# A change to a kernel

A Trainium2 kernel in Tile for eight cores. Each change is traced through the code before it is run; then its result is given, and at the end why.

## The inputs

From the reference program:

~~~python
kernel_name = 'mk_conv_preact_d1_conv_nchw256_r2_33fb9d'
_drawn_inputs = setup_float32
def setup_float32(seed: int=0):
    np.random.seed(seed)
    _w = jnp.asarray
    def _rec_inputs():
        import jax
        import jax.numpy as jnp
        _gk = jax.random.key(0)
        x = -0.0003929 + 0.9999 * jax.random.normal(jax.random.fold_in(_gk, 1), (32, 128, 32, 32), jnp.float32)
        return x
    x = _rec_inputs()
    def _L0_conv_setup():
        import jax, jax.numpy as jnp
        import numpy as np
        KERNEL = 3
        PAD = KERNEL // 2
        def cal_wfft_ortho(weight, n, cout, cin):
            nf = n // 2 + 1
            vfft = jnp.fft.rfft2(weight, s=(n, n), norm='ortho')
            vfft = jnp.transpose(vfft, (2, 3, 0, 1))
            vH = jnp.conj(jnp.swapaxes(vfft, -1, -2))
            wfft = vH @ vfft
            perturb_ratio = 1e-05
            eps = jnp.mean(jnp.diagonal(wfft, axis1=-2, axis2=-1), axis=-1) * perturb_ratio
            m = wfft.shape[-1]
            wfft = wfft + eps[..., None, None] * jnp.eye(m, dtype=wfft.dtype)
            N = vfft.shape[-2]
            I = jnp.eye(N, dtype=wfft.dtype)
            ortho = I - 2.0 * (vfft @ jnp.linalg.solve(wfft, vH))
            ortho = ortho[:, :, :cout, :cin]
            return ortho.reshape(n * nf, cout, cin)
        key = jax.random.key(0)
        k1, k2, k3 = jax.random.split(key, 3)
        B, C, H = (32, 128, 32)
        x = jax.random.normal(k1, (B, C, H, H), dtype=jnp.float32)
        weight = jax.random.normal(k2, (C, C - 1, KERNEL, KERNEL), dtype=jnp.float32) * 0.05
        bias = jax.random.normal(k3, (C,), dtype=jnp.float32) * 0.01
        return {'x': x, 'weight': weight, 'bias': bias}
    _L0_conv_all = _L0_conv_setup()
    _L0_conv_in = {k: v for k, v in _L0_conv_all.items() if k in ('weight', 'bias')}
    del _L0_conv_all
    return {'x': x, 'L0_conv_weight': _L0_conv_in['weight'], 'L0_conv_bias': _L0_conv_in['bias']}
def setup_float32(seed=0):
    import zlib
    import numpy as np
    out = dict(_drawn_inputs(seed))
    spreads = {}
    factors = {}
    for name, (base, spread) in spreads.items():
        noise = np.random.default_rng([zlib.crc32(name.encode()), seed]).standard_normal(out[name].shape)
        drawn = base * np.exp(spread * noise) if base else spread * noise
        out[name] = jnp.asarray(drawn.astype(out[name].dtype))
    for name, factor in factors.items():
        out[name] = (out[name] * factor).astype(out[name].dtype)
    return out
def setup_inputs():
    return {k: jnp.asarray(v).astype(jnp.bfloat16) for k, v in setup_float32(0).items()}
~~~

## The kernel

This version passes the check below.

~~~python
import numpy as np
import ml_dtypes
import concourse.bass as bass
from concourse import mybir
from concourse.kernels.custom_comms.mesh import (
    tile_mesh_allgather_device,
    tile_mesh_alltoall_device,
)
F32 = mybir.dt.float32
BF = mybir.dt.bfloat16
OP = mybir.AluOpType
ACT = mybir.ActivationFunctionType
AX = mybir.AxisListType
NF = 34
NS = 19
G = 4
NL = NS * G
GROUPS = [list(range(8))]
def input_shard_spec():
    return {"x": (("core_a", "core_b", "hbm"), None, None, None)}
def _freqs():
    fr = []
    for kw in range(18):
        for kh in range(18 if kw in (0, 17) else NF):
            fr.append((kh, kw))
    return fr
def _tables():
    fr = _freqs()
    n = len(fr)
    e = np.arange(8 * NL)
    kh = np.array([fr[i % n][0] for i in e], np.float64)
    kw = np.array([fr[i % n][1] for i in e], np.float64)
    wt = np.where(np.isin(kh, (0, 17)) & np.isin(kw, (0, 17)), 1.0, 2.0)
    wt = np.where(e < n, wt, 0.0)
    h, w = np.meshgrid(np.arange(32) + 1, np.arange(32) + 1, indexing="ij")
    h, w = h.ravel(), w.ravel()
    ph = 2 * np.pi * (((kh[:, None] * h + kw[:, None] * w) % NF) / NF)
    fwd = np.stack([np.cos(ph), -np.sin(ph)], 1)
    fwd = fwd.reshape(8, NL, 2, 8, 128).transpose(4, 3, 0, 2, 1)
    inv = np.stack([np.sin(ph), np.cos(ph)], 1) * (2.0 * wt / (NF * NF))[:, None, None]
    inv = inv.reshape(8, NL, 2, 1024).transpose(1, 0, 2, 3)
    disp = [(0, 0)] + [(a, b) for a in range(-2, 3) for b in range(-2, 3) if a > 0 or (a == 0 and b > 0)]
    lane = np.zeros((8, 44, 128))
    epst = np.zeros((8, 13, NL))
    for r in range(8):
        for g in range(G):
            for s in range(32):
                f = r * NL + g * NS + (s if s < NS else 0)
                for i, (a, b) in enumerate(disp):
                    p = 2 * np.pi * ((kh[f] * a + kw[f] * b) % NF) / NF
                    lane[r, i, 32 * g + s] = np.cos(p)
                    if i:
                        lane[r, 32 + i - 1, 32 * g + s] = -np.sin(p)
                    if s < NS:
                        epst[r, i, g * NS + s] = np.cos(p)
    bf = ml_dtypes.bfloat16
    return (
        np.ascontiguousarray(fwd).astype(bf),
        np.ascontiguousarray(inv).astype(bf),
        lane.astype(np.float32),
        epst.astype(np.float32),
        disp,
    )
def kernel(tc, ins, outs):
    nc = tc.nc
    x, wgt, bias, out = ins["x"], ins["L0_conv_weight"], ins["L0_conv_bias"], outs[0]
    bf = ml_dtypes.bfloat16
    fwd_np, inv_np, lane_np, eps_np, disp = _tables()
    fwd_d = nc.inline_tensor(fwd_np, name="t_fwd")
    inv_d = nc.inline_tensor(inv_np, name="t_inv")
    lane_d = nc.inline_tensor(lane_np, name="t_lane")
    eps_d = nc.inline_tensor(eps_np, name="t_eps")
    id_f_d = nc.inline_tensor(np.eye(128, dtype=np.float32), name="t_idf")
    nid_d = nc.inline_tensor(-np.eye(128, dtype=np.float32), name="t_nid")
    id_b_d = nc.inline_tensor(np.eye(128).astype(bf), name="t_idb")
    grp_np = (np.arange(128)[:, None] // 4 == np.arange(128)[None, :] // 4).astype(np.float32) / 4
    grp_d = nc.inline_tensor(grp_np, name="t_grp")
    J = np.zeros((32, 32))
    J[:16, 16:] = -np.eye(16)
    J[16:, :16] = np.eye(16)
    JT = np.kron(np.eye(4), J.T).astype(np.float32)
    jt_d = nc.inline_tensor(JT, name="t_jt")
    eye16 = np.concatenate([np.eye(16), np.zeros((16, 16))], 0)
    eye_np = np.ascontiguousarray(np.broadcast_to(np.tile(eye16, (4, 1))[:, None, :], (128, NS, 16))).astype(bf)
    eye_d = nc.inline_tensor(eye_np, name="t_eye")
    c_dram = nc.dram_tensor("c_scr", [25, 128, 128], F32)
    g_dram = nc.dram_tensor("g_scr", [8, 16, 2, G, NS, 32], BF)
    u_dram = nc.dram_tensor("u_scr", [128, 4096], BF)
    pid = nc.sync.partition_id()
    off = {}
    cur = 0
    def lay(name, size):
        nonlocal cur
        off[name] = cur
        cur += (size + 31) // 32 * 32
    lay("Y0", NL * 112 * 4)
    lay("YS0", NL * 32 * 4)
    lay("YS1", NL * 32 * 4)
    lay("YSb0", NL * 32 * 2)
    lay("YSb1", NL * 32 * 2)
    lay("Z0", NL * 128 * 2)
    lay("MTbd", NS * 128 * 4)
    lay("AM", G * NS * 16 * 4)
    lay("MTb", NS * 128 * 2)
    lay("Mtmp", 48 * 32 * 4)
    lay("Gk", 8 * NS * 32 * 2)
    lay("C", 16 * 112 * 4)
    lay("W", 2 * 16 * 32 * 4)
    lay("MP", 16 * 4 * 16 * 4)
    lay("T0", 2 * 15 * 18 * 4)
    lay("T1", 2 * 15 * 18 * 4)
    lay("T2", 2 * 15 * 18 * 4)
    lay("P0", 2 * 64 * 4)
    lay("P1", 2 * 64 * 4)
    lay("Tt", NS * 160 * 2)
    lay("small", 640)
    lay("X", 60160)
    X = off["X"]
    with (
        tc.sbuf_pool(name="cst", bufs=1) as cst,
        tc.sbuf_pool(name="big", bufs=1) as pool,
        tc.psum_pool(name="pcr", bufs=4) as pcr,
        tc.psum_pool(name="pbg", bufs=2) as pbg,
    ):
        idb = cst.tile([128, 128], BF, name="idb")
        jt = cst.tile([128, 128], F32, name="jt")
        lane = cst.tile([44, 128], F32, name="lane")
        epst = cst.tile([13, NL], F32, name="epst")
        eps_f = cst.tile([NL, 1], F32, name="eps_f")
        eye = cst.tile([128, NS, 16], BF, name="eye")
        def t(name, shape, dt, o):
            return pool.tile(shape, dt, name=name, tag="%s_%d" % (name, o), offset=o)
        def pc(shape, dt=F32, name="pc"):
            return pcr.tile(shape, dt, name=name, tag="pc")
        def pb(shape, dt=F32, name="pb"):
            return pbg.tile(shape, dt, name=name, tag="pb")
        wn = t("wn", [128, 127, 9], BF, off["Y0"])
        nc.sync.dma_start(out=wn[:], in_=wgt[:, :, :, :].rearrange("i j a b -> i j (a b)"))
        nc.sync.dma_start(out=idb[:], in_=id_b_d[:, :])
        nc.scalar.dma_start(out=jt[:], in_=jt_d[:, :])
        nid = cst.tile([128, 128], F32, name="nid")
        nc.scalar.dma_start(out=nid[:], in_=nid_d[:, :])
        nidb = cst.tile([128, 128], BF, name="nidb")
        nc.vector.tensor_copy(nidb[:], nid[:])
        jtb = cst.tile([128, 128], BF, name="jtb")
        nc.vector.tensor_copy(jtb[:], jt[:])
        nc.scalar.dma_start(out=lane[:], in_=lane_d[bass.ds(pid, 1), :, :].rearrange("o d l -> (o d) l")) if False else nc.sync.dma_start(out=lane[:], in_=lane_d[bass.ds(pid, 1), :, :].rearrange("o d l -> (o d) l"))
        nc.sync.dma_start(out=epst[:], in_=eps_d[bass.ds(pid, 1), :, :].rearrange("o d l -> (o d) l"))
        wT = t("wT", [127, 9, 128], BF, off["Y0"] + 2304)
        wTn = t("wTn", [127, 9, 128], BF, off["Y0"] + 4608)
        for a in range(9):
            ps = pc([127, 128], BF)
            nc.tensor.transpose(ps[:], wn[:, :, a], idb[:])
            nc.vector.tensor_copy(wT[:, a, :], ps[:])
            nc.scalar.mul(wTn[:, a, :], ps[:], -1.0)
        SK = t("SK", [128, 25, 128], F32, off["Y0"] + 8192)
        taps = [(a, b) for a in range(3) for b in range(3)]
        def pairs(d):
            return [
                (taps.index(p), taps.index(q))
                for p in taps
                for q in taps
                if (p[0] - q[0], p[1] - q[1]) == d
            ]
        mats = []
        for i, d in enumerate(disp):
            pr = pairs(d)
            if i == 0:
                mats.append((0, [(p, q, 0) for p, q in pr]))
            else:
                mats.append((i, [(p, q, 0) for p, q in pr] + [(q, p, 0) for p, q in pr]))
        for i, d in enumerate(disp):
            if i:
                pr = pairs(d)
                mats.append((12 + i, [(p, q, 0) for p, q in pr] + [(q, p, 1) for p, q in pr]))
        for lo in range(0, 25, 8):
            grp = mats[lo : lo + 8]
            ps = pb([128, 8, 128])
            for n_, (slot, terms) in enumerate(grp):
                for j, (p, q, sg) in enumerate(terms):
                    nc.tensor.matmul(
                        ps[:, n_, :],
                        lhsT=(wTn if sg else wT)[:, p, :],
                        rhs=wT[:, q, :],
                        start=j == 0,
                        stop=j == len(terms) - 1,
                    )
            m = len(grp)
            if lo % 16 == 0:
                nc.scalar.copy(SK[:, lo : lo + m, :], ps[:, :m, :])
            else:
                nc.vector.tensor_copy(SK[:, lo : lo + m, :], ps[:, :m, :])
        idf = t("idf", [128, 128], F32, off["Y0"] + 8192 + 12800)
        nc.sync.dma_start(out=idf[:], in_=id_f_d[:, :])
        dtmp = t("dtmp", [128, 13, 128], F32, off["Y0"] + 8192 + 12800 + 512)
        dg = cst.tile([128, 13], F32, name="dg")
        ones = cst.tile([128, 128], F32, name="ones")
        nc.gpsimd.memset(ones[:], 1e-5 / 127.0)
        idb13 = idf[:].unsqueeze(1).to_broadcast([128, 13, 128])
        nc.vector.tensor_mul(dtmp[:], SK[:, 0:13, :], idb13)
        nc.vector.reduce_sum(dg[:], dtmp[:], axis=AX.X)
        trp = pc([128, 13])
        nc.tensor.matmul(trp[:], lhsT=ones[:], rhs=dg[:], start=True, stop=True)
        tr = cst.tile([128, 13], F32, name="tr")
        nc.vector.tensor_copy(tr[:], trp[:])
        nc.vector.tensor_mul(dtmp[:], idb13, tr[:].unsqueeze(2).to_broadcast([128, 13, 128]))
        nc.vector.tensor_add(SK[:, 0:13, :], SK[:, 0:13, :], dtmp[:])
        for k in range(8):
            nc.sync.dma_start(
                out=c_dram[:, 16 * k : 16 * k + 16, :].rearrange("d i j -> i d j"),
                in_=SK[16 * k : 16 * k + 16, :, :],
            )
        trc = pc([13, 1])
        nc.tensor.matmul(trc[:], lhsT=dg[:], rhs=ones[:, 0:1], start=True, stop=True)
        trs = cst.tile([13, 1], F32, name="trs")
        nc.vector.tensor_copy(trs[:], trc[:])
        epp = pc([NL, 1])
        nc.tensor.matmul(epp[:], lhsT=epst[:], rhs=trs[:], start=True, stop=True)
        nc.vector.tensor_copy(eps_f[:], epp[:])
        at_off = {
            0: X,
            1: X + 16384,
            2: X + 30720,
            3: X + 43008,
            4: X,
            5: X + 8192,
            6: X,
            7: X + 14336,
        }
        At, Ct = {}, {}
        def load_C(k):
            Jk = 128 - 16 * k
            Ct[k] = C = t("C", [44, 16, Jk], F32, off["C"] if k else off["YS0"])
            nc.sync.dma_start(
                out=C[0:13, :, :], in_=c_dram[0:13, 16 * k : 16 * k + 16, 16 * k : 128]
            )
            nc.sync.dma_start(
                out=C[32:44, :, :], in_=c_dram[13:25, 16 * k : 16 * k + 16, 16 * k : 128]
            )
            At[k] = t("At%d" % k, [128, Jk, 32], F32, at_off[k])
        def gen_A(k, j0):
            Jk = 128 - 16 * k
            if j0 >= Jk:
                return None
            C = Ct[k]
            jn = min(32, Jk - j0)
            ps = pb([128, 2, 16, 32], name="psa")
            nc.tensor.matmul(ps[:, 0, :, 0:jn], lhsT=lane[0:13, :], rhs=C[0:13, :, j0 : j0 + jn], start=True, stop=True)
            nc.tensor.matmul(ps[:, 1, :, 0:jn], lhsT=lane[32:44, :], rhs=C[32:44, :, j0 : j0 + jn], start=True, stop=True)
            nc.vector.transpose(
                At[k][:, j0 : j0 + jn, :],
                ps[:, :, :, 0:jn].rearrange("p c i j -> p j (c i)"),
            )
            return ps
        C0 = 2
        def leaf_w():
            W = t("W", [128, 2, 16, 32], F32, off["W"])
            nc.gpsimd.memset(W[:, :, :, 16:32], 0.0)
            nc.gpsimd.memset(W[:, 0, :, :].rearrange("p i j -> p (i j)")[:, 16:512:33], 1.0)
            return W
        def bc(v, n, w):
            return v.to_broadcast([128, 2, n, w])
        def leaf(k, W):
            dv = t("dv", [128, 16], F32, off["small"])
            for p in range(16):
                n = 15 - p
                if n == 0:
                    nc.vector.reciprocal(dv[:, p : p + 1], W[:, 0, p, p : p + 1])
                    break
                w = n + min(p + 1, C0)
                T0 = t("T0", [128, 2, n, w], F32, off["T0"])
                T1 = t("T1", [128, 2, n, w], F32, off["T1"])
                T2 = t("T2", [128, 2, n, w], F32, off["T2"])
                row = bc(W[:, :, p, p + 1 : p + 1 + w].unsqueeze(2), n, w)
                cr = bc(W[:, 0, p + 1 : 16, p].unsqueeze(1).unsqueeze(3), n, w)
                ci = bc(W[:, 1, p + 1 : 16, p].unsqueeze(1).unsqueeze(3), n, w)
                nc.vector.tensor_mul(T0[:], row, cr)
                nc.vector.tensor_mul(T1[:], row, ci)
                nc.vector.reciprocal(dv[:, p : p + 1], W[:, 0, p, p : p + 1])
                nc.vector.scalar_tensor_tensor(out=T2[:, 1], in0=T0[:, 1], scalar=-1.0, in1=T1[:, 0], op0=OP.mult, op1=OP.subtract)
                nc.vector.tensor_sub(T2[:, 0], T1[:, 1], T0[:, 0])
                for c in (1, 0):
                    sub = W[:, c, p + 1 : 16, p + 1 : p + 1 + w]
                    nc.vector.scalar_tensor_tensor(out=sub, in0=T2[:, c], scalar=dv[:, p : p + 1], in1=sub, op0=OP.mult, op1=OP.add)
                e = p + 1 - C0
                if e > 0:
                    rd = t("rd", [128, 2, e], F32, off["small"] + 256 + 128 * (p % 2))
                    nc.gpsimd.tensor_scalar_mul(rd[:], W[:, :, p, 16 + C0 : 17 + p], dv[:, p : p + 1])
                    P0 = t("P0", [128, 2, n, e], F32, off["P0"])
                    P1 = t("P1", [128, 2, n, e], F32, off["P1"])
                    er = bc(rd[:].unsqueeze(2), n, e)
                    nc.gpsimd.tensor_mul(P0[:], er, bc(W[:, 0, p + 1 : 16, p].unsqueeze(1).unsqueeze(3), n, e))
                    nc.gpsimd.tensor_mul(P1[:], er, bc(W[:, 1, p + 1 : 16, p].unsqueeze(1).unsqueeze(3), n, e))
                    sub = W[:, :, p + 1 : 16, 16 + C0 : 17 + p]
                    nc.gpsimd.tensor_sub(sub, sub, P0[:])
                    nc.gpsimd.tensor_add(sub[:, 0], sub[:, 0], P1[:, 1])
                    nc.gpsimd.tensor_sub(sub[:, 1], sub[:, 1], P1[:, 0])
            return dv
        def finish(k, W, dv):
            r = t("r", [128, 16], F32, off["small"] + 64)
            tt = t("tt", [128, 16], F32, off["small"] + 128)
            nc.scalar.activation(r[:], dv[:], ACT.Sqrt, scale=-1.0)
            rr = t("rr", [128, 16], F32, off["small"] + 192)
            nc.vector.reciprocal(rr[:], r[:])
            nc.vector.scalar_tensor_tensor(out=tt[:], in0=dv[:], scalar=-1.0, in1=rr[:], op0=OP.mult, op1=OP.mult)
            nc.vector.tensor_add(tt[:], tt[:], r[:])
            MP = t("MP", [128, 16, 4, 16], F32, off["MP"])
            tb = tt[:].unsqueeze(2).to_broadcast([128, 16, 16])
            Mtmp = t("Mtmp", [128, 48, 32], F32, off["Mtmp"])
            def plane(pl, c, sg, eng):
                eng.scalar_tensor_tensor(
                    out=MP[:, :, pl, :], in0=tb, scalar=sg, in1=W[:, c, :, 16:32], op0=OP.mult, op1=OP.mult
                )
            def tr(tcol, st):
                nc.vector.transpose(
                    Mtmp[:, 16 * tcol : 16 * tcol + 16, :],
                    MP[:, :, st : st + 2, :].rearrange("p i c j -> p i (c j)"),
                )
            plane(0, 1, 0.5, nc.vector)
            plane(1, 0, 0.5, nc.vector)
            nc.scalar.mul(MP[:, :, 2, :], MP[:, :, 0, :], -1.0)
            nc.gpsimd.tensor_scalar_mul(MP[:, :, 3, :], MP[:, :, 1, :], -1.0)
            tr(2, 0)
            tr(1, 1)
            tr(0, 2)
            return Mtmp
        MTbd = t("MTbd", [128, NS, G, 32], F32, off["MTbd"])
        MTb = t("MTb", [128, NS, G, 32], BF, off["MTb"])
        nc.gpsimd.memset(MTbd[:], 0.0)
        nc.gpsimd.memset(MTb[:], 0.0)
        AM = t("AM", [128, G, NS, 16], F32, off["AM"])
        nc.gpsimd.memset(AM[:], 0.0)
        def spread_M(Mtmp, dst):
            for g in range(G):
                src = Mtmp[32 * g : 32 * g + 32, 16:48, 0:NS].rearrange("p c s -> p s c")
                nc.scalar.copy(dst[32 * g : 32 * g + 32, :, g, :], src)
        Y, YS, YSb, Z = {}, {}, {}, {}
        def chunks(k):
            return [c for c in range(2) if k > 4 * c]
        def alloc_chunk(c):
            if c == 0:
                Y[0] = t("Y0", [128, G, NS, 112], F32, off["Y0"])
            else:
                Y[1] = t("Y1", [128, G, NS, 48], F32, X + 16384)
            nc.gpsimd.memset(Y[c][:], 0.0)
        def ycols(c, k, k1=8):
            b = 16 + 64 * c
            return slice(16 * k - b, 16 * k1 - b)
        def rounds(N):
            nb, s0, res = 512 // N, 0, []
            while s0 < NS:
                m = min(2 * nb, NS - s0)
                h = (m + 1) // 2
                res.append((s0, h, m - h))
                s0 += m
            return res
        def views(ps, s0, h, h2, N):
            if h == h2:
                return [(ps[:, 0:2, 0 : h * N].rearrange("p b (s j) -> p b s j", j=N), s0, s0 + 2 * h)]
            res = [(ps[:, 0:1, 0 : h * N].rearrange("p b (s j) -> p b s j", j=N), s0, s0 + h)]
            if h2:
                res.append((ps[:, 1:2, 0 : h2 * N].rearrange("p b (s j) -> p b s j", j=N), s0 + h, s0 + h + h2))
            return res
        def bank(ps, s0, h, h2, N):
            for b, lo, m in ((0, s0, h), (1, s0 + h, h2)):
                if m:
                    yield lo, lo + m, ps[:, b, 0 : m * N].rearrange("p (s j) -> p s j", j=N)
        def prep_YS(k):
            for c in chunks(k):
                YS[c] = t("YS%d" % c, [128, G, NS, 2, 16], F32, off["YS%d" % c])
                if k == 4 * c + 1:
                    nc.gpsimd.memset(YS[c][:], 0.0)
                    continue
                src = Y[c][:, :, :, ycols(c, k, k + 1)]
                nc.gpsimd.tensor_copy(YS[c][:, :, :, 0, :], src)
                for g in range(G):
                    ps = pc([128, NS, 16])
                    nc.tensor.matmul(ps[:], lhsT=jt[:], rhs=src[:, g], start=True, stop=True)
                    nc.scalar.copy(YS[c][:, g, :, 1, :], ps[:])
        def crit(k, Mtmp):
            c = k // 4
            P = slice(32 * (k % 4), 32 * (k % 4) + 32)
            halves = [(0, 10), (10, 19)]
            psh = []
            gen_A(k + 1, 0)
            for s0, s1 in halves:
                ps = pc([128, 2, s1 - s0, 16])
                psh.append(ps)
                for v in range(2):
                    for s in range(s0, s1):
                        for g in range(G):
                            nc.tensor.matmul(
                                ps[32 * g : 32 * g + 32, v, s - s0, :],
                                lhsT=Mtmp[:, 16 - 16 * v : 48 - 16 * v, s],
                                rhs=AM[:, g, s, :],
                                start=True,
                                stop=True,
                                tile_position=(0, 32 * g),
                            )
            psS = pc([128, 16, 32])
            nc.tensor.matmul(psS[:], lhsT=nid[:], rhs=At[k + 1][:, 0:16, :], start=True, stop=False)
            def acc(cc, s0, s1, last):
                for s in range(s0, s1):
                    for g in range(G):
                        nc.tensor.matmul(
                            psS[32 * g : 32 * g + 32, :, s],
                            lhsT=YS[cc][:, g, s],
                            rhs=YS[cc][:, g, s, 0, :],
                            start=False,
                            stop=last and s == NS - 1,
                            tile_position=(0, 32 * g),
                        )
            if c == 1:
                acc(0, 0, NS, False)
            for (s0, s1), ps in zip(halves, psh):
                for g in range(G):
                    e = nc.vector.tensor_copy if g % 2 else nc.scalar.copy
                    e(YS[c][P, g, s0:s1], ps[32 * g : 32 * g + 32].rearrange("p v s i -> p s v i"))
            for s0, s1 in halves:
                acc(c, s0, s1, True)
            W = leaf_w()
            nc.vector.transpose(W[:, :, :, 0:16].rearrange("p c i j -> p j (c i)"), psS[:])
            for j0 in range(32, 128, 32):
                gen_A(k + 1, j0)
            return W
        def cast_YS(k):
            for cc in chunks(k):
                YSb[cc] = t("YSb%d" % cc, [128, G, NS, 32], BF, off["YSb%d" % cc])
                nc.gpsimd.tensor_copy(YSb[cc][:], YS[cc][:].rearrange("p g s c i -> p g s (c i)"))
        def rest(k, Mtmp):
            spread_M(Mtmp, MTbd)
            Jr = 128 - 16 * (k + 2)
            c = k // 4
            P = slice(32 * (k % 4), 32 * (k % 4) + 32)
            for s0, h, h2 in rounds(Jr):
                ps = pb([128, 2, 512], name="psy")
                for lo, hi, v in bank(ps, s0, h, h2, Jr):
                    for s in range(lo, hi):
                        for g in range(G):
                            nc.tensor.matmul(
                                v[32 * g : 32 * g + 32, s - lo, :],
                                lhsT=MTbd[:, s, g, :],
                                rhs=At[k][:, 32:, s],
                                start=True,
                                stop=True,
                                tile_position=(0, 32 * g),
                            )
                for v, lo, hi in views(ps, s0, h, h2, Jr):
                    for g in range(G):
                        nb = v.shape[1]
                        nc.scalar.copy(
                            Y[c][P, g, lo:hi, ycols(c, k + 2)].rearrange("p (b s) j -> p b s j", b=nb),
                            v[32 * g : 32 * g + 32],
                        )
            ch = chunks(k + 1)
            def schur(v, lo, hi, j0, cols):
                nc.tensor.matmul(v, lhsT=nid[:], rhs=At[k + 1][:, cols, lo:hi].rearrange("p j s -> p s j"), start=True, stop=False)
                for ci, cc in enumerate(ch):
                    for s in range(lo, hi):
                        for g in range(G):
                            nc.tensor.matmul(
                                v[32 * g : 32 * g + 32, s - lo, :],
                                lhsT=YS[cc][:, g, s],
                                rhs=Y[cc][:, g, s, j0(cc)],
                                start=False,
                                stop=ci == len(ch) - 1 and s == hi - 1,
                                tile_position=(0, 32 * g),
                            )
            ps = pc([128, NS, 16])
            schur(ps[:], 0, NS, lambda cc: ycols(cc, k + 2, k + 3), slice(16, 32))
            for g in range(G):
                Pg = slice(32 * g, 32 * g + 32)
                nc.scalar.mul(AM[Pg, g], ps[Pg], -1.0)
            N = Jr - 16
            if N <= 0:
                return
            for s0, h, h2 in rounds(N):
                ps = pb([128, 2, 512], name="pss")
                for lo, hi, v in bank(ps, s0, h, h2, N):
                    schur(v, lo, hi, lambda cc: ycols(cc, k + 3), slice(32, 128 - 16 * (k + 1)))
                for v, lo, hi in views(ps, s0, h, h2, N):
                    nc.scalar.mul(
                        At[k + 1][:, 32:, lo:hi].rearrange("p j (b s) -> p b s j", b=v.shape[1]), v, -1.0
                    )
        def aux(k, Mtmp):
            spread_M(Mtmp, MTb)
            N = 32 + 16 * k
            c = k // 4
            P = slice(32 * (k % 4), 32 * (k % 4) + 32)
            if k % 4 == 0:
                wd = 128 if c == 0 else 192
                Z[c] = t("Z%d" % c, [128, G, NS, wd], BF, off["Z0"] if c == 0 else X + 30976)
                nc.gpsimd.memset(Z[c][:], 0.0)
            Tt = t("Tt", [128, NS, N + 16], BF, off["Tt"])
            nc.gpsimd.tensor_copy(Tt[:, :, N : N + 16], eye[:])
            if k == 0:
                nc.gpsimd.tensor_copy(Tt[:, :, 0:32], Gk[:, 0])
            else:
                ch = chunks(k)[::-1]
                for s0, h, h2 in rounds(N):
                    ps = pb([128, 2, 512], name="pst")
                    for lo, hi, v in bank(ps, s0, h, h2, N):
                        for s in range(lo, hi):
                            for ci, cc in enumerate(ch):
                                n = min(N, 96) if cc == 0 else N
                                for g in range(G):
                                    nc.tensor.matmul(
                                        v[32 * g : 32 * g + 32, s - lo, 0:n],
                                        lhsT=YSb[cc][:, g, s, :],
                                        rhs=Z[cc][:, g, s, 32 : 32 + n],
                                        start=ci == 0,
                                        stop=False,
                                        tile_position=(0, 32 * g),
                                    )
                            nc.tensor.matmul(v[:, s - lo, 0:32], lhsT=nidb[:], rhs=Gk[:, k, s], start=False, stop=True)
                    for v, lo, hi in views(ps, s0, h, h2, N):
                        nc.scalar.mul(Tt[:, lo:hi, 0:N].rearrange("p (b s) j -> p b s j", b=v.shape[1]), v, -1.0)
            N2 = N + 16
            for s0, h, h2 in rounds(N2):
                ps = pb([128, 2, 512], name="psz")
                for lo, hi, v in bank(ps, s0, h, h2, N2):
                    for s in range(lo, hi):
                        nc.tensor.matmul(v[:, s - lo, :], lhsT=MTb[:, s].rearrange("p q c -> p (q c)"), rhs=Tt[:, s, :], start=True, stop=True)
                for v, lo, hi in views(ps, s0, h, h2, N2):
                    for g in range(G):
                        nc.scalar.copy(
                            Z[c][P, g, lo:hi, 32 : 32 + N2].rearrange("p (b s) j -> p b s j", b=v.shape[1]),
                            v[32 * g : 32 * g + 32],
                        )
            if k % 4 == 3:
                for g in range(G):
                    for s0, sn in ((0, 16), (16, 3)):
                        ps = pc([128, sn, 32])
                        nc.tensor.matmul(ps[:], lhsT=jtb[:], rhs=Z[c][:, g, s0 : s0 + sn, 32:64], start=True, stop=True)
                        nc.scalar.copy(Z[c][:, g, s0 : s0 + sn, 0:32], ps[:])
        load_C(0)
        W = leaf_w()
        for j0 in range(0, 128, 32):
            ps = gen_A(0, j0)
            if j0 == 0:
                nc.scalar.mul(W[:, :, :, 0:16], ps[:, :, :, 0:16], -1.0)
        for g in range(G):
            Pg = slice(32 * g, 32 * g + 32)
            nc.scalar.copy(AM[Pg, g], At[0][Pg, 16:32, 0:NS].rearrange("p j s -> p s j"))
        alloc_chunk(0)
        M = {0: finish(0, W, leaf(0, W))}
        xb = t("xb", [128, 4, 1024], BF, X + 30976)
        nc.scalar.dma_start(out=xb[:], in_=x[:, :, :, :].rearrange("b c h w -> c b (h w)"))
        grp = t("grp", [128, 128], F32, off["Tt"])
        nc.scalar.dma_start(out=grp[:], in_=grp_d[:, :])
        nc.scalar.dma_start(out=eye[:], in_=eye_d[:, :, :])
        bsb = cst.tile([128, 1], BF, name="bsb")
        nc.scalar.dma_start(out=bsb[:], in_=bias[:].rearrange("(c o) -> c o", o=1))
        Ef = t("Ef", [128, 8, 8, 2, NL], BF, off["Z0"])
        nc.scalar.dma_start(out=Ef[:], in_=fwd_d[:, :, :, :, :])
        st = cst.tile([128, 4, 2], F32, name="st")
        bst = cst.tile([128, 2, nc.vector.BN_STATS_DIM], F32, name="bst")
        mv = cst.tile([128, 4, 2], F32, name="mv")
        m2 = cst.tile([128, 4], F32, name="m2")
        for b in range(4):
            for h in range(2):
                nc.vector.bn_stats(bst[:, h, :], xb[:, b, 512 * h : 512 * h + 512])
            nc.vector.bn_aggr(mv[:, b, :], bst[:])
        nc.vector.tensor_mul(m2[:], mv[:, :, 0], mv[:, :, 0])
        nc.vector.tensor_copy(st[:, :, 0], mv[:, :, 0])
        nc.vector.tensor_add(st[:, :, 1], mv[:, :, 1], m2[:])
        gps = pc([128, 4, 2])
        nc.tensor.matmul(gps[:], lhsT=grp[:], rhs=st[:], start=True, stop=True)
        gm = cst.tile([128, 4], F32, name="gm")
        gv = cst.tile([128, 4], F32, name="gv")
        rs = cst.tile([128, 4], F32, name="rs")
        gb_ = cst.tile([128, 4], F32, name="gb_")
        s1 = cst.tile([128, 4], F32, name="s1")
        b1 = cst.tile([128, 4], F32, name="b1")
        nc.vector.tensor_copy(gm[:], gps[:, :, 0])
        nc.vector.tensor_mul(m2[:], gm[:], gm[:])
        nc.vector.tensor_sub(gv[:], gps[:, :, 1], m2[:])
        nc.vector.tensor_scalar(gv[:], gv[:], 0.0, 1e-5, op0=OP.max, op1=OP.add)
        nc.scalar.activation(gv[:], gv[:], ACT.Sqrt)
        nc.vector.reciprocal(rs[:], gv[:])
        nc.vector.scalar_tensor_tensor(out=gb_[:], in0=gm[:], scalar=-1.0, in1=rs[:], op0=OP.mult, op1=OP.mult)
        nc.vector.tensor_scalar(s1[:], rs[:], -1.0, 1.0, op0=OP.mult, op1=OP.add)
        nc.vector.tensor_scalar(b1[:], gb_[:], -1.0, bsb[:, 0:1], op0=OP.mult, op1=OP.add) if False else nc.vector.scalar_tensor_tensor(out=b1[:], in0=gb_[:], scalar=-1.0, in1=bsb[:].to_broadcast([128, 4]), op0=OP.mult, op1=OP.add)
        gbf = t("gbf", [128, 4, 1024], BF, off["Gk"])
        for b in range(4):
            nc.gpsimd.tensor_scalar(gbf[:, b, :], xb[:, b, :], rs[:, b : b + 1], gb_[:, b : b + 1], op0=OP.mult, op1=OP.add)
        u0 = t("u0", [128, 4, 1024], BF, off["YS1"])
        for b in range(4):
            nc.gpsimd.tensor_scalar(u0[:, b, :], xb[:, b, :], s1[:, b : b + 1], b1[:, b : b + 1], op0=OP.mult, op1=OP.add)
        nc.sync.dma_start(out=u_dram[:, :], in_=u0[:].rearrange("p b s -> p (b s)"))
        gT = t("gT", [128, 8, 4, 128], BF, X + 39168)
        for b in range(4):
            for h in range(2):
                ps = pc([128, 4, 128], BF)
                for j in range(4):
                    sc = 4 * h + j
                    nc.tensor.transpose(ps[:, j, :], gbf[:, b, 128 * sc : 128 * sc + 128], idb[:])
                nc.scalar.copy(gT[:, 4 * h : 4 * h + 4, b, :], ps[:])
        Gh = t("Gh", [128, 8, 2 * NL, 4], BF, X + 47360)
        for b in range(4):
            for r0 in range(0, 8, 3):
                rn = min(3, 8 - r0)
                ps = pc([128, rn, 2 * NL])
                for sc in range(8):
                    nc.tensor.matmul(
                        ps[:],
                        lhsT=gT[:, sc, b, :],
                        rhs=Ef[:, sc, r0 : r0 + rn].rearrange("p r c f -> p r (c f)"),
                        start=sc == 0,
                        stop=sc == 7,
                    )
                nc.scalar.copy(Gh[:, r0 : r0 + rn, :, b], ps[:])
        Gr = t("Gr", [128, 8, 2 * NL * 4], BF, X + 30976)
        tile_mesh_alltoall_device(
            tc, Gr[:], Gh[:].rearrange("p r f b -> p r (f b)"), replica_groups=GROUPS
        )
        Go = t("Go", [128, 2 * NL, 8, 4], BF, off["YS1"])
        nc.gpsimd.tensor_copy(Go[:], Gr[:].rearrange("p r (f b) -> p f r b", b=4))
        for k in range(8):
            nc.sync.dma_start(
                out=g_dram[k].rearrange("i c g s b -> i (c g s b)"),
                in_=Go[16 * k : 16 * k + 16].rearrange("p f r b -> p (f r b)"),
            )
        Gk = t("Gk", [128, 8, NS, 32], BF, off["Gk"])
        for g in range(G):
            for c in range(2):
                nc.sync.dma_start(
                    out=Gk[32 * g + 16 * c : 32 * g + 16 * c + 16],
                    in_=g_dram[:, :, c, g, :, :].rearrange("k i s b -> i k s b"),
                )
        for k in range(7):
            load_C(k + 1)
            if k == 4:
                alloc_chunk(1)
            if k == 0:
                prep_YS(1)
            W = crit(k, M[k])
            dv = leaf(k + 1, W)
            if k < 6:
                rest(k, M[k])
            aux(k, M[k])
            cast_YS(k + 1)
            if k + 2 < 8:
                prep_YS(k + 2)
            M[k + 1] = finish(k + 1, W, dv)
        aux(7, M[7])
        Einv = t("Einv", [NL, 8, 2, 1024], BF, off["Y0"])
        nc.sync.dma_start(out=Einv[:], in_=inv_d[:, :, :, :])
        Xs = t("Xs", [128, NL, 64], BF, X)
        for f0 in range(0, NL, 8):
            fn = min(8, NL - f0)
            ps = pc([128, 8, 64])
            for f in range(f0, f0 + fn):
                g, s = divmod(f, NS)
                lo, hi = ps[0:64, f - f0, :], ps[64:128, f - f0, :]
                nc.tensor.matmul(lo, lhsT=Z[1][:, g, s, 64:128], rhs=Z[1][:, g, s, 0:64], start=True, stop=False, tile_position=(0, 0))
                nc.tensor.matmul(hi, lhsT=Z[1][:, g, s, 128:192], rhs=Z[1][:, g, s, 0:64], start=True, stop=True, tile_position=(0, 64))
                nc.tensor.matmul(lo, lhsT=Z[0][:, g, s, 64:128], rhs=Z[0][:, g, s, 0:64], start=False, stop=True, tile_position=(0, 0))
            nc.scalar.copy(Xs[:, f0 : f0 + fn, :], ps[:, 0:fn, :])
        Xt = t("Xt", [NL, 8, 2, 4, 128], BF, X + 9728)
        for c in range(2):
            for r in range(8):
                ps = pc([NL, 4, 128], BF)
                for b in range(4):
                    nc.tensor.transpose(ps[:, b, :], Xs[:, :, 32 * c + 4 * r + b], idb[:])
                nc.vector.tensor_scalar_mul(Xt[:, r, c], ps[:], eps_f[:, 0:1])
        Xr = t("Xr", [NL, 8, 2, 4, 128], BF, X + 30976)
        tile_mesh_alltoall_device(
            tc,
            Xr[:].rearrange("p r c b m -> p r (c b m)"),
            Xt[:].rearrange("p r c b m -> p r (c b m)"),
            replica_groups=GROUPS,
        )
        u1 = t("u1", [128, 4, 1024], BF, off["Gk"])
        nc.sync.dma_start(out=u1[:].rearrange("p b s -> p (b s)"), in_=u_dram[:, :])
        ob = t("ob", [128, 4, 1024], BF, X)
        for b in range(4):
            ps = pb([128, 2, 512], name="pso")
            for i in range(16):
                r, c = divmod(i, 2)
                for h in range(2):
                    nc.tensor.matmul(ps[:, h, :], lhsT=Xr[:, r, c, b, :], rhs=Einv[:, r, c, 512 * h : 512 * h + 512], start=i == 0, stop=i == 15)
            nc.vector.tensor_add(ob[:, b, :], ps[:].rearrange("p h s -> p (h s)"), u1[:, b, :])
        ev = t("ev", [128, 8, 4096], BF, off["YS0"])
        tile_mesh_allgather_device(
            tc, ev[:], ob[:].rearrange("p b s -> p (b s)"), "R P F -> S P R F", replica_groups=GROUPS
        )
        nc.sync.dma_start(
            out=out[:, :, :, :].rearrange("b c h w -> c b (h w)"),
            in_=ev[:].rearrange("p r (b s) -> p (r b) s", b=4),
        )
~~~

## The check

Each version is built for the chip and then run in the instruction-level simulator with its race detector on. The run must end, and the outputs must be finite and agree with the reference within bounds. A version can fail by a data race, a semaphore race, a deadlock, NaN or inf, wrong values, a read of memory that it has not written, or a refusal by the build. The simulator fills memory that was never written with NaN and refuses most reads of bytes that still belong to an earlier tile. Tile gives a tile its slot at its first write; tiles of one tag take their slots in the order in which the code first writes them, while other ready work may be reordered; a deadlock over slots is found when the kernel is built.

## Change 1, to the kernel above

~~~diff
--- before.py
+++ after.py
@@ -16,6 +16,7 @@
 G = 4
 NL = NS * G
 GROUPS = [list(range(8))]
+SCHED = {mybir.EngineType.PE, mybir.EngineType.Activation, mybir.EngineType.DVE}
 def input_shard_spec():
     return {"x": (("core_a", "core_b", "hbm"), None, None, None)}
 def _freqs():
@@ -106,12 +107,10 @@
     lay("Gk", 8 * NS * 32 * 2)
     lay("C", 16 * 112 * 4)
     lay("W", 2 * 16 * 32 * 4)
-    lay("MP", 16 * 4 * 16 * 4)
-    lay("T0", 2 * 15 * 18 * 4)
-    lay("T1", 2 * 15 * 18 * 4)
-    lay("T2", 2 * 15 * 18 * 4)
-    lay("P0", 2 * 64 * 4)
-    lay("P1", 2 * 64 * 4)
+    lay("T0", 2 * 15 * 16 * 4)
+    lay("T1", 2 * 15 * 16 * 4)
+    lay("T2", 2 * 15 * 16 * 4)
+    lay("Mtmp1", 48 * 32 * 4)
     lay("Tt", NS * 160 * 2)
     lay("small", 640)
     lay("X", 60160)
@@ -119,7 +118,9 @@
     with (
         tc.sbuf_pool(name="cst", bufs=1) as cst,
         tc.sbuf_pool(name="big", bufs=1) as pool,
-        tc.psum_pool(name="pcr", bufs=4) as pcr,
+        tc.psum_pool(name="pcr", bufs=2) as pcr,
+        tc.psum_pool(name="pss", bufs=1) as pss,
+        tc.psum_pool(name="pga", bufs=1) as pga,
         tc.psum_pool(name="pbg", bufs=2) as pbg,
     ):
         idb = cst.tile([128, 128], BF, name="idb")
@@ -238,21 +239,16 @@
                 out=C[32:44, :, :], in_=c_dram[13:25, 16 * k : 16 * k + 16, 16 * k : 128]
             )
             At[k] = t("At%d" % k, [128, Jk, 32], F32, at_off[k])
-        def gen_A(k, j0):
-            Jk = 128 - 16 * k
-            if j0 >= Jk:
+        def gen_A(k, b):
+            if b >= 8 - k:
                 return None
             C = Ct[k]
-            jn = min(32, Jk - j0)
-            ps = pb([128, 2, 16, 32], name="psa")
-            nc.tensor.matmul(ps[:, 0, :, 0:jn], lhsT=lane[0:13, :], rhs=C[0:13, :, j0 : j0 + jn], start=True, stop=True)
-            nc.tensor.matmul(ps[:, 1, :, 0:jn], lhsT=lane[32:44, :], rhs=C[32:44, :, j0 : j0 + jn], start=True, stop=True)
-            nc.vector.transpose(
-                At[k][:, j0 : j0 + jn, :],
-                ps[:, :, :, 0:jn].rearrange("p c i j -> p j (c i)"),
-            )
+            j = slice(16 * b, 16 * b + 16)
+            ps = pga.tile([128, 2, 16, 16], F32, name="psa", tag="psa")
+            nc.tensor.matmul(ps[:, 0], lhsT=lane[0:13, :], rhs=C[0:13, :, j], start=True, stop=True)
+            nc.tensor.matmul(ps[:, 1], lhsT=lane[32:44, :], rhs=C[32:44, :, j], start=True, stop=True)
+            nc.vector.transpose(At[k][:, j, :], ps[:].rearrange("p c i j -> p j (c i)"))
             return ps
-        C0 = 2
         def leaf_w():
             W = t("W", [128, 2, 16, 32], F32, off["W"])
             nc.gpsimd.memset(W[:, :, :, 16:32], 0.0)
@@ -267,7 +263,7 @@
                 if n == 0:
                     nc.vector.reciprocal(dv[:, p : p + 1], W[:, 0, p, p : p + 1])
                     break
-                w = n + min(p + 1, C0)
+                w = 16
                 T0 = t("T0", [128, 2, n, w], F32, off["T0"])
                 T1 = t("T1", [128, 2, n, w], F32, off["T1"])
                 T2 = t("T2", [128, 2, n, w], F32, off["T2"])
@@ -282,19 +278,6 @@
                 for c in (1, 0):
                     sub = W[:, c, p + 1 : 16, p + 1 : p + 1 + w]
                     nc.vector.scalar_tensor_tensor(out=sub, in0=T2[:, c], scalar=dv[:, p : p + 1], in1=sub, op0=OP.mult, op1=OP.add)
-                e = p + 1 - C0
-                if e > 0:
-                    rd = t("rd", [128, 2, e], F32, off["small"] + 256 + 128 * (p % 2))
-                    nc.gpsimd.tensor_scalar_mul(rd[:], W[:, :, p, 16 + C0 : 17 + p], dv[:, p : p + 1])
-                    P0 = t("P0", [128, 2, n, e], F32, off["P0"])
-                    P1 = t("P1", [128, 2, n, e], F32, off["P1"])
-                    er = bc(rd[:].unsqueeze(2), n, e)
-                    nc.gpsimd.tensor_mul(P0[:], er, bc(W[:, 0, p + 1 : 16, p].unsqueeze(1).unsqueeze(3), n, e))
-                    nc.gpsimd.tensor_mul(P1[:], er, bc(W[:, 1, p + 1 : 16, p].unsqueeze(1).unsqueeze(3), n, e))
-                    sub = W[:, :, p + 1 : 16, 16 + C0 : 17 + p]
-                    nc.gpsimd.tensor_sub(sub, sub, P0[:])
-                    nc.gpsimd.tensor_add(sub[:, 0], sub[:, 0], P1[:, 1])
-                    nc.gpsimd.tensor_sub(sub[:, 1], sub[:, 1], P1[:, 0])
             return dv
         def finish(k, W, dv):
             r = t("r", [128, 16], F32, off["small"] + 64)
@@ -304,9 +287,9 @@
             nc.vector.reciprocal(rr[:], r[:])
             nc.vector.scalar_tensor_tensor(out=tt[:], in0=dv[:], scalar=-1.0, in1=rr[:], op0=OP.mult, op1=OP.mult)
             nc.vector.tensor_add(tt[:], tt[:], r[:])
-            MP = t("MP", [128, 16, 4, 16], F32, off["MP"])
+            MP = t("MP", [128, 16, 4, 16], F32, off["T0"])
             tb = tt[:].unsqueeze(2).to_broadcast([128, 16, 16])
-            Mtmp = t("Mtmp", [128, 48, 32], F32, off["Mtmp"])
+            Mtmp = t("Mtmp", [128, 48, 32], F32, off["Mtmp1" if k % 2 else "Mtmp"])
             def plane(pl, c, sg, eng):
                 eng.scalar_tensor_tensor(
                     out=MP[:, :, pl, :], in0=tb, scalar=sg, in1=W[:, c, :, 16:32], op0=OP.mult, op1=OP.mult
@@ -397,17 +380,18 @@
                                 stop=True,
                                 tile_position=(0, 32 * g),
                             )
-            psS = pc([128, 16, 32])
+            psS = pss.tile([128, 16, 32], F32, name="psS", tag="psS")
             nc.tensor.matmul(psS[:], lhsT=nid[:], rhs=At[k + 1][:, 0:16, :], start=True, stop=False)
-            def acc(cc, s0, s1, last):
+            last = {}
+            def acc(cc, s0, s1, fin):
                 for s in range(s0, s1):
                     for g in range(G):
-                        nc.tensor.matmul(
+                        last["pe"] = nc.tensor.matmul(
                             psS[32 * g : 32 * g + 32, :, s],
                             lhsT=YS[cc][:, g, s],
                             rhs=YS[cc][:, g, s, 0, :],
                             start=False,
-                            stop=last and s == NS - 1,
+                            stop=fin and s == NS - 1,
                             tile_position=(0, 32 * g),
                         )
             if c == 1:
@@ -415,14 +399,15 @@
             for (s0, s1), ps in zip(halves, psh):
                 for g in range(G):
                     e = nc.vector.tensor_copy if g % 2 else nc.scalar.copy
-                    e(YS[c][P, g, s0:s1], ps[32 * g : 32 * g + 32].rearrange("p v s i -> p s v i"))
+                    last["dve" if g % 2 else "act"] = e(YS[c][P, g, s0:s1], ps[32 * g : 32 * g + 32].rearrange("p v s i -> p s v i"))
+            gen_A(k + 1, 1)
             for s0, s1 in halves:
                 acc(c, s0, s1, True)
             W = leaf_w()
             nc.vector.transpose(W[:, :, :, 0:16].rearrange("p c i j -> p j (c i)"), psS[:])
-            for j0 in range(32, 128, 32):
-                gen_A(k + 1, j0)
-            return W
+            for b in range(2, 8):
+                gen_A(k + 1, b)
+            return W, last
         def cast_YS(k):
             for cc in chunks(k):
                 YSb[cc] = t("YSb%d" % cc, [128, G, NS, 32], BF, off["YSb%d" % cc])
@@ -535,10 +520,10 @@
                         nc.scalar.copy(Z[c][:, g, s0 : s0 + sn, 0:32], ps[:])
         load_C(0)
         W = leaf_w()
-        for j0 in range(0, 128, 32):
-            ps = gen_A(0, j0)
-            if j0 == 0:
-                nc.scalar.mul(W[:, :, :, 0:16], ps[:, :, :, 0:16], -1.0)
+        for b in range(8):
+            ps = gen_A(0, b)
+            if b == 0:
+                nc.scalar.mul(W[:, :, :, 0:16], ps[:], -1.0)
         for g in range(G):
             Pg = slice(32 * g, 32 * g + 32)
             nc.scalar.copy(AM[Pg, g], At[0][Pg, 16:32, 0:NS].rearrange("p j s -> p s j"))
@@ -634,15 +619,17 @@
                 alloc_chunk(1)
             if k == 0:
                 prep_YS(1)
-            W = crit(k, M[k])
+            with tc.manual_schedule(engines=SCHED):
+                W, last = crit(k, M[k])
             dv = leaf(k + 1, W)
-            if k < 6:
-                rest(k, M[k])
-            aux(k, M[k])
-            cast_YS(k + 1)
-            if k + 2 < 8:
-                prep_YS(k + 2)
             M[k + 1] = finish(k + 1, W, dv)
+            with tc.issue_after(last["pe"].ins), tc.issue_after(last["act"].ins):
+                if k < 6:
+                    rest(k, M[k])
+                aux(k, M[k])
+                cast_YS(k + 1)
+                if k + 2 < 8:
+                    prep_YS(k + 2)
         aux(7, M[7])
         Einv = t("Einv", [NL, 8, 2, 1024], BF, off["Y0"])
         nc.sync.dma_start(out=Einv[:], in_=inv_d[:, :, :, :])
~~~

### Trace

1. The hunks in order.
 - `SCHED` is a set of three engine types.
 - In the layout, `MP`, `P0` and `P1` go, `T0`–`T2` shrink to 1920 bytes each, and `Mtmp1` (6144) is added.
 - In PSUM, `pcr` goes from 4 to 2 bufs and the pools `pss` and `pga` (1 buf each) are added.
 - `gen_A` works on 16-column blocks in a `[128, 2, 16, 16]` F32 tile of tag `psa`, where it used a `[128, 2, 16, 32]` tile of tag `pb`.
 - `leaf` takes `w = 16` and loses its GpSimd part.
 - `finish` puts `MP` at `off["T0"]` and alternates `Mtmp` by the parity of `k`.
 - `crit` puts `psS` in `pss`, records the last `acc` matmul and the last ACT and DVE copies into `YS`, and calls `gen_A(k + 1, 1)` before the final `acc`.
 - The preamble loops over 8 blocks.
 - The main loop wraps `crit` in `manual_schedule`, moves `finish` before `rest`, and wraps the remainder in `issue_after`.

2. SBUF space. `T0`–`T2` went from 3 × 2176 to 3 × 1920. The net change is −4096 − 6528 − 1024 + 5760 + 6144 = +256.
 The layout runs: Y0 34048, YS 19456 (53504), YSb 9728 (63232), Z0 19456 (82688), MTbd 9728 (92416), AM 4864, MTb 4864 (102144), Mtmp 6144 (108288), Gk 9728 (118016), C 7168 (125184), W 4096 (129280), T 5760 (135040), Mtmp1 6144 (141184), Tt 6080 (147264), small 640 (147904), X 60160 (208064).
 The `cst` tiles padded to 32 bytes come to about 4320, giving 212384. About 212,800 bytes are usable, so about 400 bytes remain. It fits, if narrowly.

3. PSUM space. `pcr` holds 2 banks, `pss` 1, `pga` 1, and `pbg` 2 tiles of 4 KiB, which is 4 banks. That makes 8 of 8. A `psa` tile is 2·16·16·4 = 2048 bytes, exactly one bank. It fits.

4. Does `leaf` with `w = 16` miss columns? At p = 0 the row slice is 1:17, at p = 7 it is 8:24, at p = 14 it is 15:31. Row p is nonzero in the identity half only up to column 16+p, and p+1 … p+16 ends exactly there. The removed GpSimd part covered columns 18 … 16+p, now inside the slice. The largest T tile is 2·15·16·4 = 1920 bytes. The arithmetic is unchanged and the question closes.

5. Does `MP` at `off["T0"]` or the earlier `finish` overwrite live data? `MP` spans 4096 bytes: T0, T1 and 256 bytes of T2. Those T tiles are last read in `leaf(k + 1, W)`, before `finish`, and the next T0 comes after `tr(0, 2)` has read `MP`. For k = 0, `finish(1)` writes `Mtmp1` while `rest(0)` and `aux(0)` read `Mtmp`. `finish(2)` reuses `Mtmp` after `aux(0)` in the code. At k = 6, `finish(7)` writes `Mtmp1` while M[6] is in `Mtmp`. Parity closes it.

6. Can two `pcr` slots deadlock `crit`? `psh` takes both slots, and until its copies nothing else in `crit` takes tag `pc`: `psS` is in `pss` and `gen_A` in `pga`. The earlier `pc` tiles of `aux` and `prep_YS` have readers that precede. The `issue_after` edges lead from later instructions to the last `acc` and the last ACT copy, so they form no cycle with data edges. How strictly `manual_schedule` excludes other work is not printed. The printed order shows no cycle.

7. `gen_A` shapes. `b >= 8 - k` matches Jk/16 blocks: 8 for k = 0, 4 for k = 4, 1 for k = 7. In the rearrange `p c i j -> p j (c i)`, c has stride 256 = 16·16, so (c i) merges. The transpose gives 16 blocks of 32 columns into `At[k][:, j, :]`. Each half is written with `start=True` and neither accumulates, so the second clearing the bank's bits loses no data.

8. Which banks and which array rows do the two matmuls of `gen_A` use? They are `nc.tensor.matmul(ps[:, 0], lhsT=lane[0:13, :], ...)` and `nc.tensor.matmul(ps[:, 1], lhsT=lane[32:44, :], ...)`.
 The first has K = 13 starting at partition 0, so it sits in the row tile at row 0. The second has K = 12 starting at partition 32, so it sits in the row tile at row 32. The Trainium skill's TensorE page takes the row position from where the operands start in SBUF, and says matmuls in distinct row groups run concurrently, starting about 4 ns apart.
 Before, each half of `[2, 16, 32]` was 16·32·4 = 2048 bytes, so `ps[:, 0]` and `ps[:, 1]` lay in different banks. Now each half is 16·16·4 = 1024 bytes, so both lie in the one bank of `pga`. Both write all 128 partitions, hence all four quadrants of that bank.

9. Does anything order these two writes? They write disjoint bytes and have no data dependency. Both are on PE, so the queue gives issue order only. The Trainium skill's PSUM page states that different row tiles cannot access one bank at the same time, that software must synchronise them, and that two TensorE writes from different row tiles of one tiling mode into one bank × quadrant raise a collision or give wrong sums. Tile's bank tracking serialises pairs on two different engines; two TensorE instructions get queue order alone, which does not suffice across row tiles. `manual_schedule` on PE also fixes only order, and the preamble calls lie outside it anyway. Nothing in `gen_A` stands between the two matmuls, so the suspicion stands.

10. Other pairs. Block b+1's first matmul waits for the transpose of block b through the single `psa` slot. The `acc` and `psh` matmuls use K = 128 with `tile_position=(0, 32 * g)`, which are column tiles on disjoint partitions of a bank, and that is allowed. The ACT read of `ps` in the preamble and the DVE transpose share a bank but are two engines, which Tile serialises.

11. Weighing. Space, slots, elimination and buffer parity all close. What remains is the unordered pair of PE writes from row tiles 0 and 32 into one bank. It is met first at `gen_A(0, 0)`, before the main loop, and recurs at each block on every schedule. The forecast is a PSUM bank conflict, reported as a data race. A lesser risk is that the unseen scheduling contexts cause a build-time deadlock.

Verdict before the run: it fails with a data race (chance of passing: 9 in 100).

### Result

The version failed with a data race.

~~~text
concourse.bass_interp.WorkerRaceCondition: Worker process crashed during simulation: 1 (exit code 1), 2 (exit code 1), 3 (exit code 1), 4 (exit code 1), 5 (exit code 1), 6 (exit code 1), 7 (exit code 1), 8 (exit code 1)
Worker 1 raised bass_rust.PsumBankConflict: PSUM bank conflict (core 0): PE WRITE(psa_374) and the earlier PE WRITE(psa_374) both use PSUM bank 3, partitions 0-31, and nothing orders them: the earlier instruction is PE instruction #585 and engine PE is only synchronized with PE instructions through #552. PSUM collision: two Tensor Engine matmuls from different row tiles (stationary operands at SBUF partitions 0 and 32, tiling mode 32x128) write the same PSUM bank quadrant (partitions 0-127 and 0-127) without ordering. The PE array runs different row tiles of one tiling mode concurrently; on tr [cut]
Prior Instruction I-375 :  PE Matmult wait:S[DMAHW4_88]>=48 out=[dt.float32@psa_374_set:[[512, 128], [1, 256]]] in=[dt.float32@C_367_set:[[2048, 13], [128, 16], [1, 16]], dt.float32@lane_116_set:[[128, 13], [1, 128]]] start_tensor_calc=True stop_tensor_calc=True tile_size=(32, 128) tile_position=(0, 0)  update:S[PE_88]++1 layer=timed_kernel
Current Instruction I-376 :  PE Matmult wait:S[DMAHW5_88]>=48 out=[dt.float32@psa_374_set+256:[[512, 128], [1, 256]]] in=[dt.float32@C_367_set+65536:[[2048, 12], [128, 16], [1, 16]], dt.float32@lane_116_set+4096:[[128, 12], [1, 128]]] start_tensor_calc=True stop_tensor_calc=True tile_size=(32, 128) tile_position=(32, 0)  update:S[PE_88]++1 layer=timed_kernel
Prior Instruction Traceback:
File "kernel.py", line 524, in kernel
ps = gen_A(0, b)
File "kernel.py", line 248, in gen_A
nc.tensor.matmul(ps[:, 0], lhsT=lane[0:13, :], rhs=C[0:13, :, j], start=True, stop=True)
~~~

## Trying a fix

Step 9 found this. I-375 and I-376 are the two `gen_A` matmuls at tile positions (0, 0) and (32, 0); the second starts 256 floats into `psa_374`, still in bank 3. Both products must come from one row tile, because the eight PSUM banks are already taken.

~~~diff
--- before.py
+++ after.py
@@ -42,5 +42,5 @@
     inv = inv.reshape(8, NL, 2, 1024).transpose(1, 0, 2, 3)
     disp = [(0, 0)] + [(a, b) for a in range(-2, 3) for b in range(-2, 3) if a > 0 or (a == 0 and b > 0)]
-    lane = np.zeros((8, 44, 128))
+    lane = np.zeros((8, 25, 256))
     epst = np.zeros((8, 13, NL))
     for r in range(8):
@@ -52,5 +52,5 @@
                     lane[r, i, 32 * g + s] = np.cos(p)
                     if i:
-                        lane[r, 32 + i - 1, 32 * g + s] = -np.sin(p)
+                        lane[r, 12 + i, 128 + 32 * g + s] = -np.sin(p)
                     if s < NS:
                         epst[r, i, g * NS + s] = np.cos(p)
@@ -113,5 +113,5 @@
     lay("Mtmp1", 48 * 32 * 4)
     lay("Tt", NS * 160 * 2)
-    lay("small", 640)
+    lay("small", 256)
     lay("X", 60160)
     X = off["X"]
@@ -126,5 +126,5 @@
         idb = cst.tile([128, 128], BF, name="idb")
         jt = cst.tile([128, 128], F32, name="jt")
-        lane = cst.tile([44, 128], F32, name="lane")
+        lane = cst.tile([25, 256], F32, name="lane")
         epst = cst.tile([13, NL], F32, name="epst")
         eps_f = cst.tile([NL, 1], F32, name="eps_f")
@@ -232,10 +232,7 @@
         def load_C(k):
             Jk = 128 - 16 * k
-            Ct[k] = C = t("C", [44, 16, Jk], F32, off["C"] if k else off["YS0"])
+            Ct[k] = C = t("C", [25, 16, Jk], F32, off["C"] if k else off["YS0"])
             nc.sync.dma_start(
-                out=C[0:13, :, :], in_=c_dram[0:13, 16 * k : 16 * k + 16, 16 * k : 128]
-            )
-            nc.sync.dma_start(
-                out=C[32:44, :, :], in_=c_dram[13:25, 16 * k : 16 * k + 16, 16 * k : 128]
+                out=C[:], in_=c_dram[:, 16 * k : 16 * k + 16, 16 * k : 128]
             )
             At[k] = t("At%d" % k, [128, Jk, 32], F32, at_off[k])
@@ -246,6 +243,6 @@
             j = slice(16 * b, 16 * b + 16)
             ps = pga.tile([128, 2, 16, 16], F32, name="psa", tag="psa")
-            nc.tensor.matmul(ps[:, 0], lhsT=lane[0:13, :], rhs=C[0:13, :, j], start=True, stop=True)
-            nc.tensor.matmul(ps[:, 1], lhsT=lane[32:44, :], rhs=C[32:44, :, j], start=True, stop=True)
+            nc.tensor.matmul(ps[:, 0], lhsT=lane[:, 0:128], rhs=C[:, :, j], start=True, stop=True)
+            nc.tensor.matmul(ps[:, 1], lhsT=lane[:, 128:256], rhs=C[:, :, j], start=True, stop=True)
             nc.vector.transpose(At[k][:, j, :], ps[:].rearrange("p c i j -> p j (c i)"))
             return ps
~~~

Both matmuls now contract 25 rows from partition 0, so queue order suffices in their shared bank. Zero rows in each half of `lane` leave the sums unchanged. `lane` grows by 512 bytes and `small` gives back 384, which only the removed `rd` needed, for a total of 212512. The remaining risk is a scheduling or ordering fault that the early stop hid. Chance of passing: 82 in 100.

The patched version passed the check.

The run bears out the cause: both `gen_A` matmuls now use one row tile, and no later fault appeared, though the patched version was not run on a chip. The patch cures the fault and keeps the one-bank `psa`. The try's "must come from one row tile" is too strong: a `pb` tile with halves in two banks, as before the change, needs no ninth bank. The cut of `small` was not tested alone.

## Why change 1 failed

The deciding rule is in the message and in the Trainium skill's PSUM page: different row tiles of one tiling mode may not write one bank × quadrant unordered. Before the change each half of `[128, 2, 16, 32]` spanned 2048 bytes, so the row tiles wrote different banks. The failing version would go wrong on a chip too: the skill measured error 1004 for such writes at four or more fp32 columns per matmul, and here each writes 256.

The trace in hindsight. The forecast was right, by the right cause. Steps 8 and 9 decided it, and step 11 placed it at `gen_A(0, 0)`, which fits the traceback.

Step 5 stands: `MP` is 16·4·16·4 = 4096 bytes and T0 plus T1 are 3840, which leaves the 256 bytes of T2 that it names. Step 4 is too strong in "The arithmetic is unchanged": the removed GpSimd part scaled row p by `dv` before the products, and the new code scales after them, so the formula is the same but the rounding of those columns may differ. The verdict does not rest on it.

Step 6 left the unprinted behaviour of `manual_schedule` open. The failing version got past the build, so no build-time slot deadlock arose in it, and the patched version keeps those contexts and passed. Step 11's lesser deadlock risk is thereby settled.

To carry over. When a PSUM tile shrinks, recompute which bank each matmul output falls in, and check that matmuls of one tiling mode whose operands start in different 32-partition row groups do not now share a bank and quadrant unordered.
